# First version of a hand-synchronised five-engine kernel for conditioned channel mixing, a squared-ReLU and latent-expert FFN, LayerNorm and residual

A Trainium2 kernel in raw Bass, reviewed for correctness before it was run.

## The reference

~~~python
import numpy as np
import jax
import jax.numpy as jnp
def _softmax(x, axis=-1):
    return jax.nn.softmax(x, axis=axis)
def _gelu(x):
    return jax.nn.gelu(x, approximate=True)
def _silu(x):
    return jax.nn.silu(x)
def _sigmoid(x):
    return jax.nn.sigmoid(x)
def _layernorm(x, axis=-1, eps=1e-05):
    m = jnp.mean(x, axis=axis, keepdims=True)
    v = jnp.var(x, axis=axis, keepdims=True)
    return (x - m) / jnp.sqrt(v + eps)
def _scatter_add(tgt, idx, src, axis=0):
    return tgt.at[idx].add(src)
def _segment_sum(src, seg, n):
    return jax.ops.segment_sum(src, seg, n)
kernel_name = 'mk_adaln_ffn_d1_seqx_r8_42eab4'
def setup_inputs(seed: int=0):
    np.random.seed(seed)
    _w = jnp.asarray
    def _rec_inputs():
        import jax
        import jax.numpy as jnp
        _rk = jax.random.key(seed)
        x = -0.000125 + 0.9999 * jax.random.normal(jax.random.fold_in(_rk, 1), (64, 32, 512), jnp.float32)
        _lenS = 32 - jax.random.randint(jax.random.fold_in(_rk, 7), (64,), 0, max(1, 32 // 4) + 1, jnp.int32)
        _lenS2 = 32 - jax.random.randint(jax.random.fold_in(_rk, 8), (64,), 0, max(1, 32 // 4) + 1, jnp.int32)
        cond_128 = 0.0061147 + 1.02565 * jax.random.normal(jax.random.fold_in(_rk, 11), (64, 128), jnp.float32)
        return (x, cond_128)
    x, cond_128 = _rec_inputs()
    def _L0_cond_setup():
        import jax, jax.numpy as jnp
        import numpy as np
        K = 8
        T = 1.0
        D_EMBD = 128
        IN_C = 32
        OUT_C = 32
        BS = 32
        H = 512
        HID = 128
        key = jax.random.key(seed)
        ks = jax.random.split(key, 10)
        s = lambda fan_in: 1.0 / np.sqrt(fan_in)
        return {'x': jax.random.normal(ks[0], (BS, IN_C, H), dtype=jnp.float32), 'embedding': jax.random.normal(ks[1], (BS, D_EMBD), dtype=jnp.float32), 'W0': jax.random.normal(ks[2], (D_EMBD, HID), dtype=jnp.float32) * s(D_EMBD), 'b0': jnp.zeros((HID,), dtype=jnp.float32), 'W1': jax.random.normal(ks[3], (HID, HID), dtype=jnp.float32) * s(HID), 'b1': jnp.zeros((HID,), dtype=jnp.float32), 'W2': jax.random.normal(ks[4], (HID, K), dtype=jnp.float32) * s(HID), 'b2': jnp.zeros((K,), dtype=jnp.float32), 'weight': jax.random.normal(ks[5], (K, OUT_C, IN_C, 1), dtype=jnp.float32) * s(IN_C), 'bias_k': jax.random.normal(ks[6], (K, OUT_C), dtype=jnp.float32) * 0.1}
    _L0_cond_all = _L0_cond_setup()
    _L0_cond_in = {k: v for k, v in _L0_cond_all.items() if k in ('W0', 'b0', 'W1', 'b1', 'W2', 'b2', 'weight', 'bias_k')}
    del _L0_cond_all
    def _L0_ffn_setup():
        import jax, jax.numpy as jnp
        import numpy as np
        HID, INT, LAT, NE, K = (512, 1024, 256, 8, 2)
        LN_EPS = 1e-05
        def _layernorm(x, gamma, beta):
            mu = jnp.mean(x, axis=-1, keepdims=True)
            var = jnp.var(x, axis=-1, keepdims=True)
            return (x - mu) * jax.lax.rsqrt(var + LN_EPS) * gamma + beta
        key = jax.random.key(seed)
        ks = jax.random.split(key, 8)
        s = lambda d: 1.0 / np.sqrt(d)
        return {'hidden_states': jax.random.normal(ks[0], (4, 256, HID), jnp.float32), 'gate_w': jax.random.normal(ks[1], (HID, NE), jnp.float32) * s(HID), 'up_w': jax.random.normal(ks[2], (HID, INT), jnp.float32) * s(HID), 'down_w': jax.random.normal(ks[3], (INT, HID), jnp.float32) * s(INT), 'fc1_w': jax.random.normal(ks[4], (HID, LAT), jnp.float32) * s(HID), 'fc2_w': jax.random.normal(ks[5], (LAT, HID), jnp.float32) * s(LAT), 'expert_w': jax.random.normal(ks[6], (LAT, LAT), jnp.float32), 'ln_gamma': jnp.ones((HID,), jnp.float32), 'ln_beta': jnp.zeros((HID,), jnp.float32)}
    _L0_ffn_all = _L0_ffn_setup()
    _L0_ffn_in = {k: v for k, v in _L0_ffn_all.items() if k in ('gate_w', 'up_w', 'down_w', 'fc1_w', 'fc2_w', 'expert_w', 'ln_gamma', 'ln_beta')}
    del _L0_ffn_all
    return {'x': x, 'cond_128': cond_128, 'L0_cond_W0': _L0_cond_in['W0'], 'L0_cond_b0': _L0_cond_in['b0'], 'L0_cond_W1': _L0_cond_in['W1'], 'L0_cond_b1': _L0_cond_in['b1'], 'L0_cond_W2': _L0_cond_in['W2'], 'L0_cond_b2': _L0_cond_in['b2'], 'L0_cond_weight': _L0_cond_in['weight'], 'L0_cond_bias_k': _L0_cond_in['bias_k'], 'L0_ffn_gate_w': _L0_ffn_in['gate_w'], 'L0_ffn_up_w': _L0_ffn_in['up_w'], 'L0_ffn_down_w': _L0_ffn_in['down_w'], 'L0_ffn_fc1_w': _L0_ffn_in['fc1_w'], 'L0_ffn_fc2_w': _L0_ffn_in['fc2_w'], 'L0_ffn_expert_w': _L0_ffn_in['expert_w'], 'L0_ffn_ln_gamma': _L0_ffn_in['ln_gamma'], 'L0_ffn_ln_beta': _L0_ffn_in['ln_beta']}
def reference(x, cond_128, L0_cond_W0, L0_cond_b0, L0_cond_W1, L0_cond_b1, L0_cond_W2, L0_cond_b2, L0_cond_weight, L0_cond_bias_k, L0_ffn_gate_w, L0_ffn_up_w, L0_ffn_down_w, L0_ffn_fc1_w, L0_ffn_fc2_w, L0_ffn_expert_w, L0_ffn_ln_gamma, L0_ffn_ln_beta):
    import jax
    import jax.numpy as jnp
    def _L0_cond_ref(x, embedding, W0, b0, W1, b1, W2, b2, weight, bias_k):
        import jax, jax.numpy as jnp
        import numpy as np
        K = 8
        T = 1.0
        D_EMBD = 128
        IN_C = 32
        OUT_C = 32
        BS = 32
        H = 512
        HID = 128
        h = jax.nn.gelu(embedding @ W0 + b0, approximate=False)
        h = jax.nn.gelu(h @ W1 + b1, approximate=False)
        att = jax.nn.softmax((h @ W2 + b2) / T, axis=-1)
        agg_w = jnp.einsum('bk,koi->boi', att, weight[..., 0])
        agg_b = att @ bias_k
        out = jnp.einsum('boi,bih->boh', agg_w, x) + agg_b[:, :, None]
        return out
    def _L0_ffn_ref(hidden_states, gate_w, up_w, down_w, fc1_w, fc2_w, expert_w, ln_gamma, ln_beta):
        import jax, jax.numpy as jnp
        import numpy as np
        HID, INT, LAT, NE, K = (512, 1024, 256, 8, 2)
        LN_EPS = 1e-05
        def _layernorm(x, gamma, beta):
            mu = jnp.mean(x, axis=-1, keepdims=True)
            var = jnp.var(x, axis=-1, keepdims=True)
            return (x - mu) * jax.lax.rsqrt(var + LN_EPS) * gamma + beta
        logits = jnp.einsum('bsh,he->bse', hidden_states, gate_w)
        routing_weights, selected_experts = jax.lax.top_k(logits, K)
        h = jax.nn.relu(jnp.einsum('bsh,hi->bsi', hidden_states, up_w)) ** 2
        shared_out = jnp.einsum('bsi,ih->bsh', h, down_w)
        x_latent = jnp.einsum('bsh,hl->bsl', hidden_states, fc1_w)
        expert_out = jnp.einsum('bsl,lm->bsm', x_latent, expert_w)
        moe_out = expert_out * jnp.sum(routing_weights, axis=-1, keepdims=True)
        routed_out = jnp.einsum('bsl,lh->bsh', moe_out, fc2_w)
        return _layernorm(shared_out + routed_out, ln_gamma, ln_beta)
    x = x + _L0_ffn_ref(_L0_cond_ref(x, cond_128, L0_cond_W0, L0_cond_b0, L0_cond_W1, L0_cond_b1, L0_cond_W2, L0_cond_b2, L0_cond_weight, L0_cond_bias_k), L0_ffn_gate_w, L0_ffn_up_w, L0_ffn_down_w, L0_ffn_fc1_w, L0_ffn_fc2_w, L0_ffn_expert_w, L0_ffn_ln_gamma, L0_ffn_ln_beta)
    return x
_drawn_inputs = setup_inputs
def setup_inputs(seed=0):
    import zlib
    import numpy as np
    out = dict(_drawn_inputs(seed))
    spreads = {'L0_cond_b0': (0.0, 0.1),
     'L0_cond_b1': (0.0, 0.1),
     'L0_cond_b2': (0.0, 0.1),
     'L0_ffn_ln_gamma': (1.0, 0.2),
     'L0_ffn_ln_beta': (0.0, 0.1)}
    factors = {}
    for name, (base, spread) in spreads.items():
        noise = np.random.default_rng([zlib.crc32(name.encode()), seed]).standard_normal(out[name].shape)
        drawn = base * np.exp(spread * noise) if base else spread * noise
        out[name] = jnp.asarray(drawn.astype(out[name].dtype))
    for name, factor in factors.items():
        out[name] = (out[name] * factor).astype(out[name].dtype)
    return out
~~~

## The kernel

A first version; none has passed the check yet.

The kernel computes the conditioning MLP and softmax once, and builds per-batch 32×32 mixing matrices as block-diagonal 128×128 tiles. It folds expert_w·fc2 into one matrix, then streams 2048 tokens in four blocks of 512. Large products use float32r hi/lo splits with three matmuls each, so accuracy stays close to fp32. Weights stay resident in SBUF, the middle blocks run in per-engine loops, and all ordering is by explicit semaphores. The next block's mixing overlaps the current block's down projection, and Pool computes x+beta and the inverse deviation.

~~~python
import concourse.bass as bass
from concourse import mybir
from contextlib import ExitStack
def adaln_ffn_kernel(
    nc: bass.Bass,
    x: bass.AP,
    cond: bass.AP,
    W0: bass.AP,
    b0: bass.AP,
    W1: bass.AP,
    b1: bass.AP,
    W2: bass.AP,
    b2: bass.AP,
    weight: bass.AP,
    bias_k: bass.AP,
    gate_w: bass.AP,
    up_w: bass.AP,
    down_w: bass.AP,
    fc1_w: bass.AP,
    fc2_w: bass.AP,
    expert_w: bass.AP,
    gamma: bass.AP,
    beta: bass.AP,
    out: bass.AP,
):
    fp32 = mybir.dt.float32
    f32r = mybir.dt.float32r
    ALU = mybir.AluOpType
    ACT = mybir.ActivationFunctionType
    AX = mybir.AxisListType
    NB, C, HID = x.shape
    D = cond.shape[1]
    K = W2.shape[1]
    NE = gate_w.shape[1]
    INT = up_w.shape[1]
    LAT = fc1_w.shape[1]
    P = 128
    G = P // C
    NT = NB // G
    TB = 4
    TOK = TB * P
    NBLK = NT // TB
    HC, IC, LC = HID // P, INT // P, LAT // P
    EPS = 1e-5
    WB = 4
    UPC = INT // 4
    DNC = IC // 4
    SC = 512
    UP_BANK = [m % WB for m in range(IC)]
    LAT_BANK = [0, 1]
    GATE_BANK = 2
    MIX_BANK = [3, 0, 2, 3]
    TOP_BANK = 1
    x_v = x.rearrange("(n g) c h -> (g c) n h", g=G)
    out_v = out.rearrange("(n g) c h -> (g c) n h", g=G)
    up_v = up_w.rearrange("(k p) n -> p k n", p=P)
    down_v = down_w.rearrange("(k p) n -> p k n", p=P)
    fc1_v = fc1_w.rearrange("(k p) n -> p k n", p=P)
    fc2_v = fc2_w.rearrange("(k p) n -> p k n", p=P)
    expert_v = expert_w.rearrange("(k p) n -> p k n", p=P)
    gate_v = gate_w.rearrange("(k p) n -> p k n", p=P)
    ctx = ExitStack()
    with ctx:
        def sb(name, shape, dt=fp32):
            return ctx.enter_context(nc.sbuf_tensor(name, shape, dt))
        def sem(name):
            return ctx.enter_context(nc.semaphore(name))
        up_hi = sb("up_hi", [P, HC, INT], f32r)
        up_lo = sb("up_lo", [P, HC, INT], f32r)
        down_hi = sb("down_hi", [P, IC, HID], f32r)
        down_lo = sb("down_lo", [P, IC, HID], f32r)
        fc1_hi = sb("fc1_hi", [P, HC, LAT], f32r)
        fc1_lo = sb("fc1_lo", [P, HC, LAT], f32r)
        q_hi = sb("q_hi", [P, LC, HID], f32r)
        q_lo = sb("q_lo", [P, LC, HID], f32r)
        gate_hl = sb("gate_hl", [P, HC, P], f32r)
        h_hi = sb("h_hi", [P, HC, TOK], f32r)
        h_lo = sb("h_lo", [P, HC, TOK], f32r)
        sq_hi = sb("sq_hi", [P, IC, TOK], f32r)
        sq_lo = sb("sq_lo", [P, IC, TOK], f32r)
        lat_hi = sb("lat_hi", [P, LC, TOK], f32r)
        lat_lo = sb("lat_lo", [P, LC, TOK], f32r)
        x_cur = sb("x_cur", [P, TB, HID])
        h_full = sb("h_full", [P, 2, TOK])
        relu_sq = sb("relu_sq", [P, 2, TOK])
        y_buf = sb("y_buf", [P, 2, HID])
        late = sb("late", [P, IC * HID])
        up_raw = late[:, :].rearrange("p (k n) -> p k n", k=HC)
        down_raw = late[:, :].rearrange("p (k n) -> p k n", k=IC)
        x_beta = late[:, 0:TB * HID].rearrange("p (t n) -> p t n", t=TB)
        out_buf = late[:, TB * HID:2 * TB * HID].rearrange("p (t n) -> p t n", t=TB)
        top8 = sb("top8", [P, TB, NE])
        top2 = sb("top2", [P, TB])
        stats = sb("stats", [P, 6])
        mv = sb("mv", [P, 2])
        rstd = sb("rstd", [P, 1])
        agg = sb("agg", [P, NT, C])
        mix = sb("mix", [P, TB, P])
        agg_b = sb("agg_b", [P, NB * C])
        gamma_b = sb("gamma_b", [P, HID])
        beta_b = sb("beta_b", [P, HID])
        fc1_raw = sb("fc1_raw", [P, HC, LAT])
        fc2_raw = sb("fc2_raw", [P, LC, HID])
        expert_raw = sb("expert_raw", [P, LC, LAT])
        gate_sb = expert_raw[0:2 * NE, :, :].rearrange("p k n -> p (k n)")
        expert_T = sb("expert_T", [P, LC, LAT])
        gate_raw = sb("gate_raw", [P, HC, NE])
        cond_in = sb("cond_in", [NB, D])
        cond_T = sb("cond_T", [D, NB])
        w0_sb = sb("w0_sb", [D, D])
        w1_sb = sb("w1_sb", [D, D])
        w2_sb = sb("w2_sb", [D, K])
        b0_sb = sb("b0_sb", [D, 1])
        b1_sb = sb("b1_sb", [D, 1])
        b2_sb = sb("b2_sb", [1, K])
        weight_sb = relu_sq[0:K, :, :].rearrange("k a n -> k (a n)")
        bias_sb = sb("bias_sb", [K, C])
        hid1 = sb("hid1", [D, NB])
        hid2 = sb("hid2", [D, NB])
        att = sb("att", [NB, K])
        att_T = sb("att_T", [K, NB])
        neg_max = sb("neg_max", [NB, 1])
        exp_sum = sb("exp_sum", [NB, 1])
        exp_inv = sb("exp_inv", [NB, 1])
        att_bias = y_buf[0:K, :, :]
        ident = sb("ident", [P, P])
        pick = sb("pick", [2 * NE, NE])
        ones = sb("ones", [K, P])
        half = sb("half", [P, 1])
        warm = sb("warm", [P, 1])
        ps = ctx.enter_context(nc.psum_tensor("ps", [P, 8, TOK], fp32))
        EMB = ps[:, 4, 0:NB]
        H1 = ps[:, 4, 64:64 + NB]
        H2 = ps[:, 4, 128:128 + NB]
        LOGIT = ps[0:NB, 4, 192:192 + K]
        ATT_T = ps[0:K, 4, 256:256 + NB]
        EXP_T = ps[:, 5, :].rearrange("p (c n) -> p c n", c=LC)
        Q = [ps[:, 6, :], ps[:, 7, :]]
        AGG = ps[:, 1, :].rearrange("p (c b) -> p c b", b=NB)
        AGG_B_BANK = [5, 4, 6, 7]
        def agg_src(q, g, tiles):
            return AGG[q * C:(q + 1) * C, :, g:tiles * G:G]
        def agg_part(g, q):
            return agg[g * C:(g + 1) * C, :, q:C:G].rearrange("i n c -> i c n")
        def mix_part(g, q):
            return mix[g * C:(g + 1) * C, :, g * C + q:(g + 1) * C:G].rearrange("i t c -> i c t")
        def shared(t):
            return ps[:, 4 + t % 2, :]
        def routed(t):
            return ps[:, 6 + t % 2, :]
        cond_loaded = sem("cond_loaded")
        w0_loaded = sem("w0_loaded")
        w1_loaded = sem("w1_loaded")
        mix_loaded = sem("mix_loaded")
        expert_loaded = sem("expert_loaded")
        fc2_loaded = sem("fc2_loaded")
        x_loaded = sem("x_loaded")
        up_loaded = [sem(f"up_loaded{i}") for i in range(4)]
        fc1_loaded = sem("fc1_loaded")
        gate_loaded = sem("gate_loaded")
        down_loaded = [sem(f"down_loaded{i}") for i in range(4)]
        affine_loaded = sem("affine_loaded")
        stored = [sem(f"stored{t}") for t in range(TB)]
        zeroed = sem("zeroed")
        const_ready = sem("const_ready")
        dve_const = sem("dve_const")
        emb_done = sem("emb_done")
        emb_copied = sem("emb_copied")
        expT_done = sem("expT_done")
        expT_copied = sem("expT_copied")
        h1_done = sem("h1_done")
        gelu_done = sem("gelu_done")
        h2_done = sem("h2_done")
        logit_done = sem("logit_done")
        max_done = sem("max_done")
        exp_done = sem("exp_done")
        inv_done = sem("inv_done")
        att_done = sem("att_done")
        attT_done = sem("attT_done")
        attT_copied = sem("attT_copied")
        agg_done = sem("agg_done")
        q_done = sem("q_done")
        q_hi_ready = sem("q_hi_ready")
        q_lo_ready = sem("q_lo_ready")
        attb_ready = sem("attb_ready")
        aggb_done = sem("aggb_done")
        aggb_copied = sem("aggb_copied")
        mix0_act = sem("mix0_act")
        mix0_dve = sem("mix0_dve")
        agg_act = sem("agg_act")
        agg_dve = sem("agg_dve")
        up_hi_ready = sem("up_hi_ready")
        up_lo_ready = sem("up_lo_ready")
        fc1_hi_ready = sem("fc1_hi_ready")
        fc1_lo_ready = sem("fc1_lo_ready")
        gate_hi_ready = sem("gate_hi_ready")
        gate_lo_ready = sem("gate_lo_ready")
        down_hi_ready = sem("down_hi_ready")
        down_lo_ready = sem("down_lo_ready")
        mix_ready = sem("mix_ready")
        mix_done = sem("mix_done")
        h_ready = sem("h_ready")
        h_hi_ready = sem("h_hi_ready")
        h_lo_ready = sem("h_lo_ready")
        up_done = sem("up_done")
        relu_done = sem("relu_done")
        square_done = sem("square_done")
        sq_hi_ready = sem("sq_hi_ready")
        sq_lo_ready = sem("sq_lo_ready")
        lat_done = sem("lat_done")
        lat_hi_ready = sem("lat_hi_ready")
        lat_lo_ready = sem("lat_lo_ready")
        gate_done = sem("gate_done")
        gate_copied = sem("gate_copied")
        logits_done = sem("logits_done")
        top8_done = sem("top8_done")
        top2_done = sem("top2_done")
        routed_done = sem("routed_done")
        scaled_done = sem("scaled_done")
        shared_done = sem("shared_done")
        y_done = sem("y_done")
        stats_done = sem("stats_done")
        mv_done = sem("mv_done")
        rstd_done = sem("rstd_done")
        gamma_done = sem("gamma_done")
        final_done = sem("final_done")
        xbeta_ready = sem("xbeta_ready")
        block = ctx.enter_context(nc.Block())
        @block.sync
        def _(sp):
            sp.dma_start(cond_in[:, :], cond).then_inc(cond_loaded, 16)
            sp.dma_start(w0_sb[:, :], W0).then_inc(w0_loaded, 16)
            sp.dma_start(w1_sb[:, :], W1).then_inc(w1_loaded, 16)
            sp.dma_start(expert_raw[:, :, :], expert_v).then_inc(expert_loaded, 16)
            sp.dma_start(fc2_raw[:, :, :], fc2_v).then_inc(fc2_loaded, 16)
            sp.dma_start(x_cur[:, :, :], x_v[:, 0:TB, :]).then_inc(x_loaded, 16)
            for i in range(4):
                sp.dma_start(up_raw[:, :, i * UPC:(i + 1) * UPC],
                             up_v[:, :, i * UPC:(i + 1) * UPC]).then_inc(up_loaded[i], 16)
            sp.dma_start(fc1_raw[:, :, :], fc1_v).then_inc(fc1_loaded, 16)
            sp.dma_start(gate_raw[:, :, :], gate_v).then_inc(gate_loaded, 16)
            sp.dma_start(gamma_b[:, :], gamma.partition_broadcast(P)).then_inc(affine_loaded, 16)
            sp.dma_start(beta_b[:, :], beta.partition_broadcast(P)).then_inc(affine_loaded, 16)
            sp.wait_ge(up_hi_ready, 4)
            sp.wait_ge(up_lo_ready, 4)
            for i in range(4):
                sp.dma_start(down_raw[:, i * DNC:(i + 1) * DNC, :],
                             down_v[:, i * DNC:(i + 1) * DNC, :]).then_inc(down_loaded[i], 16)
            def load_next_x(b):
                sp.wait_ge(mix_done, HC * (b + 1))
                sp.wait_ge(xbeta_ready, b + 1)
                sp.dma_start(x_cur[:, :, :], x_v[:, bass.ds((b + 1) * TB, TB), :]).then_inc(x_loaded, 16)
            def store_block(b):
                for t in range(TB):
                    sp.wait_ge(final_done, TB * b + t + 1)
                    sp.dma_start(out_v[:, bass.ds(b * TB + t, 1), :],
                                 out_buf[:, t:t + 1, :]).then_inc(stored[t], 16)
            with sp.Fori(0, NBLK - 1) as b:
                load_next_x(b)
                store_block(b)
            store_block(NBLK - 1)
            for t in range(TB):
                sp.wait_ge(stored[t], 16 * NBLK)
        @block.gpsimd
        def _(pool):
            nc.gpsimd.memset(ident[:, :], 0.0).then_inc(zeroed, 1)
            nc.gpsimd.memset(pick[:, :], 0.0).then_inc(zeroed, 1)
            pool.wait_ge(zeroed, 2)
            nc.gpsimd.affine_select(out=ident[:, :], in_=ident[:, :], compare_op=ALU.not_equal, fill=1.0,
                                    base=0, pattern=[[-1, P]], channel_multiplier=1).then_inc(const_ready, 1)
            nc.gpsimd.affine_select(out=pick[:, :], in_=pick[:, :], compare_op=ALU.not_equal, fill=1.0,
                                    base=0, pattern=[[-1, NE]], channel_multiplier=1).then_inc(zeroed, 1)
            pool.wait_ge(zeroed, 3)
            nc.gpsimd.affine_select(out=pick[:, :], in_=pick[:, :], compare_op=ALU.not_equal, fill=1.0,
                                    base=-NE, pattern=[[-1, NE]], channel_multiplier=1).then_inc(const_ready, 1)
            nc.gpsimd.memset(mix[:, :, :], 0.0).then_inc(const_ready, 1)
            nc.gpsimd.memset(half[:, :], -0.5).then_inc(const_ready, 1)
            pool.wait_ge(attT_copied, 1)
            pool.wait_ge(mix_loaded, 64)
            for i in range(NBLK):
                nb = SC // C
                if i >= 2:
                    pool.wait_ge(aggb_done, i - 1)
                nc.gpsimd.tensor_tensor(
                    att_bias[:, i % 2, :].rearrange("k (b o) -> k b o", o=C),
                    att_T[:, i * nb:(i + 1) * nb].unsqueeze(2).to_broadcast([K, nb, C]),
                    bias_sb[:, :].unsqueeze(1).to_broadcast([K, nb, C]), ALU.mult).then_inc(attb_ready, 1)
            pool.wait_ge(agg_act, 2 * G)
            pool.wait_ge(agg_dve, 2 * G)
            def next_mix(b):
                pool.wait_ge(mix_done, HC * (b + 1))
                pool.wait_ge(xbeta_ready, b + 1)
                for g in range(G):
                    if g > 0:
                        pool.wait_ge(mix_ready, G * b + g)
                    r = slice(g * C, (g + 1) * C)
                    nc.gpsimd.tensor_copy(mix[r, :, r], agg[r, bass.ds((b + 1) * TB, TB), :]).then_inc(mix_ready, 1)
            def x_plus_beta(b):
                pool.wait_ge(x_loaded, 16 * (b + 1))
                pool.wait_ge(final_done, TB * b)
                nc.gpsimd.tensor_tensor(x_beta, x_cur[:, :, :],
                                        beta_b[:, :].unsqueeze(1).to_broadcast([P, TB, HID]),
                                        ALU.add).then_inc(xbeta_ready, 1)
            def inverse_deviations(b):
                for t in range(TB):
                    pool.wait_ge(mv_done, 2 * (TB * b + t + 1))
                    nc.gpsimd.tensor_tensor(rstd[:, :], mv[:, 1:2], half[:, :], ALU.pow).then_inc(rstd_done, 1)
            pool.wait_ge(affine_loaded, 32)
            pool.wait_ge(down_hi_ready, 4)
            pool.wait_ge(down_lo_ready, 4)
            with pool.Fori(0, NBLK - 1) as b:
                x_plus_beta(b)
                next_mix(b)
                pool.wait_ge(mix_ready, G * (b + 1))
                inverse_deviations(b)
            x_plus_beta(NBLK - 1)
            inverse_deviations(NBLK - 1)
        @block.scalar
        def _(act):
            act.dma_start(b0_sb[:, :], b0.unsqueeze(1)).then_inc(w0_loaded, 16)
            act.dma_start(b1_sb[:, :], b1.unsqueeze(1)).then_inc(w1_loaded, 16)
            act.dma_start(w2_sb[:, :], W2).then_inc(mix_loaded, 16)
            act.dma_start(b2_sb[:, :], b2.unsqueeze(0)).then_inc(mix_loaded, 16)
            act.dma_start(weight_sb, weight.rearrange("k o i u -> k (o i u)")).then_inc(mix_loaded, 16)
            act.dma_start(bias_sb[:, :], bias_k).then_inc(mix_loaded, 16)
            act.wait_ge(dve_const, 1)
            nc.scalar.activation(warm[:, :], warm[:, :], ACT.Gelu)
            act.wait_ge(w0_loaded, 32)
            act.wait_ge(h1_done, 1)
            nc.scalar.activation(hid1[:, :], H1, ACT.Gelu, bias=b0_sb[:, :]).then_inc(gelu_done, 1)
            act.wait_ge(w1_loaded, 32)
            act.wait_ge(h2_done, 1)
            nc.scalar.activation(hid2[:, :], H2, ACT.Gelu, bias=b1_sb[:, :]).then_inc(gelu_done, 1)
            act.wait_ge(logit_done, 1)
            act.wait_ge(max_done, 1)
            nc.scalar.activation(att[:, :], LOGIT, ACT.Exp, bias=neg_max[:, :],
                                 accum_out=exp_sum[:, :]).then_inc(exp_done, 1)
            def split_up(i):
                cols = slice(i * UPC, (i + 1) * UPC)
                act.wait_ge(up_loaded[i], 16)
                nc.scalar.copy(up_hi[:, :, cols], up_raw[:, :, cols]).then_inc(up_hi_ready, 1)
            def q_high(lc):
                act.wait_ge(q_done, lc + 1)
                nc.scalar.copy(q_hi[:, lc, :], Q[lc]).then_inc(q_hi_ready, 1)
            def agg_bias(i):
                act.wait_ge(aggb_done, i + 1)
                nc.scalar.copy(agg_b[:, i * SC:(i + 1) * SC], ps[:, AGG_B_BANK[i], :]).then_inc(aggb_copied, 1)
            def mix_high(b):
                for c in range(HC):
                    act.wait_ge(h_ready, HC * b + c + 1)
                    nc.scalar.copy(h_hi[:, c, :], h_full[:, c % 2, :]).then_inc(h_hi_ready, 1)
            q_high(0)
            split_up(0)
            act.wait_ge(const_ready, 3)
            act.wait_ge(agg_done, 1)
            for q in (0, 1):
                for g in range(G):
                    nc.scalar.copy(mix_part(g, q), agg_src(q, g, TB)).then_inc(mix0_act, 1)
            agg_bias(0)
            for q in (0, 1):
                for g in range(G):
                    nc.scalar.copy(agg_part(g, q), agg_src(q, g, NT)).then_inc(agg_act, 1)
            mix_high(0)
            split_up(1)
            q_high(1)
            split_up(2)
            split_up(3)
            for i in range(1, NBLK):
                agg_bias(i)
            act.wait_ge(fc1_loaded, 16)
            nc.scalar.copy(fc1_hi[:, :, :], fc1_raw[:, :, :]).then_inc(fc1_hi_ready, 1)
            act.wait_ge(gate_loaded, 16)
            act.wait_ge(dve_const, 2)
            nc.scalar.copy(gate_hl[:, :, 0:NE], gate_raw[:, :, :]).then_inc(gate_hi_ready, 1)
            def relu_square(b, m):
                act.wait_ge(up_done, IC * b + m + 1)
                act.wait_ge(sq_lo_ready, IC * b + max(m - 1, 0))
                nc.scalar.activation(relu_sq[:, m % 2, :], ps[:, UP_BANK[m], :], ACT.Relu).then_inc(relu_done, 1)
                act.wait_ge(relu_done, IC * b + m + 1)
                nc.scalar.activation(relu_sq[:, m % 2, :], relu_sq[:, m % 2, :], ACT.Square).then_inc(square_done, 1)
            def latent_gate(b):
                for lc in range(LC):
                    act.wait_ge(lat_done, LC * b + lc + 1)
                    nc.scalar.copy(lat_hi[:, lc, :], ps[:, LAT_BANK[lc], :]).then_inc(lat_hi_ready, 1)
                act.wait_ge(gate_done, b + 1)
                nc.scalar.copy(gate_sb, ps[0:2 * NE, GATE_BANK, :]).then_inc(gate_copied, 1)
            def scale_routed(b):
                act.wait_ge(top2_done, b + 1)
                for t in range(TB):
                    act.wait_ge(routed_done, TB * b + t + 1)
                    act.wait_ge(final_done, TB * b + max(t - 1, 0))
                    nc.scalar.mul(y_buf[:, t % 2, :], routed(t), top2[:, t:t + 1]).then_inc(scaled_done, 1)
            def down_high(i):
                ks = slice(i * DNC, (i + 1) * DNC)
                act.wait_ge(down_loaded[i], 16)
                nc.scalar.copy(down_hi[:, ks, :], down_raw[:, ks, :]).then_inc(down_hi_ready, 1)
            for m in range(IC):
                relu_square(0, m)
                if m % 2 == 1:
                    down_high(m // 2)
            latent_gate(0)
            mix_high(1)
            scale_routed(0)
            with act.Fori(1, NBLK - 1) as b:
                for m in range(IC):
                    relu_square(b, m)
                latent_gate(b)
                mix_high(b + 1)
                scale_routed(b)
            for m in range(IC):
                relu_square(NBLK - 1, m)
            latent_gate(NBLK - 1)
            scale_routed(NBLK - 1)
        @block.vector
        def _(dve):
            nc.vector.memset(warm[:, :], 0.0).then_inc(dve_const, 1)
            nc.vector.memset(gate_hl[:, :, :].bitcast(mybir.dt.uint32), 0).then_inc(dve_const, 1)
            nc.vector.memset(ones[:, :], 1.0).then_inc(dve_const, 1)
            dve.wait_ge(emb_done, 1)
            nc.vector.tensor_copy(cond_T[:, :], EMB).then_inc(emb_copied, 1)
            dve.wait_ge(expT_done, 1)
            nc.vector.tensor_copy(expert_T[:, :, :], EXP_T).then_inc(expT_copied, 1)
            dve.wait_ge(logit_done, 1)
            nc.vector.tensor_reduce(neg_max[:, :], LOGIT, AX.X, ALU.max, negate=True).then_inc(max_done, 1)
            dve.wait_ge(exp_done, 1)
            nc.vector.reciprocal(exp_inv[:, :], exp_sum[:, :]).then_inc(inv_done, 1)
            dve.wait_ge(inv_done, 1)
            nc.vector.tensor_scalar(att[:, :], att[:, :], exp_inv[:, :], None, ALU.mult).then_inc(att_done, 1)
            dve.wait_ge(attT_done, 1)
            nc.vector.tensor_copy(att_T[:, :], ATT_T).then_inc(attT_copied, 1)
            def split_up(i):
                cols = slice(i * UPC, (i + 1) * UPC)
                dve.wait_ge(up_hi_ready, i + 1)
                nc.vector.tensor_tensor(up_lo[:, :, cols], up_raw[:, :, cols],
                                        up_hi[:, :, cols].bitcast(fp32), ALU.subtract).then_inc(up_lo_ready, 1)
            def q_low(lc):
                dve.wait_ge(q_hi_ready, lc + 1)
                nc.vector.tensor_tensor(q_lo[:, lc, :], Q[lc], q_hi[:, lc, :].bitcast(fp32),
                                        ALU.subtract).then_inc(q_lo_ready, 1)
            def mix_bias(b, c):
                dve.wait_ge(mix_done, HC * b + c + 1)
                dve.wait_ge(h_hi_ready, HC * b + max(c - 1, 0))
                dve.wait_ge(h_lo_ready, HC * b + max(c - 1, 0))
                nc.vector.tensor_tensor(h_full[:, c % 2, :], ps[:, MIX_BANK[c], :],
                                        agg_b[:, bass.ds(b * TOK, TOK)], ALU.add).then_inc(h_ready, 1)
            def mix_low(b, c):
                dve.wait_ge(h_hi_ready, HC * b + c + 1)
                nc.vector.tensor_tensor(h_lo[:, c, :], h_full[:, c % 2, :], h_hi[:, c, :].bitcast(fp32),
                                        ALU.subtract).then_inc(h_lo_ready, 1)
            def mix_block(b):
                mix_bias(b, 0)
                for c in range(HC):
                    if c + 1 < HC:
                        mix_bias(b, c + 1)
                    mix_low(b, c)
            dve.wait_ge(const_ready, 3)
            dve.wait_ge(agg_done, 1)
            for q in (2, 3):
                for g in range(G):
                    nc.vector.tensor_copy(mix_part(g, q), agg_src(q, g, TB)).then_inc(mix0_dve, 1)
            for q in (2, 3):
                for g in range(G):
                    nc.vector.tensor_copy(agg_part(g, q), agg_src(q, g, NT)).then_inc(agg_dve, 1)
            q_low(0)
            split_up(0)
            dve.wait_ge(aggb_copied, 1)
            mix_block(0)
            split_up(1)
            q_low(1)
            split_up(2)
            split_up(3)
            dve.wait_ge(fc1_hi_ready, 1)
            nc.vector.tensor_tensor(fc1_lo[:, :, :], fc1_raw[:, :, :], fc1_hi[:, :, :].bitcast(fp32),
                                    ALU.subtract).then_inc(fc1_lo_ready, 1)
            dve.wait_ge(gate_hi_ready, 1)
            nc.vector.tensor_tensor(gate_hl[:, :, NE:2 * NE], gate_raw[:, :, :],
                                    gate_hl[:, :, 0:NE].bitcast(fp32), ALU.subtract).then_inc(gate_lo_ready, 1)
            dve.wait_ge(aggb_copied, NBLK)
            def split_square(b, m):
                dve.wait_ge(square_done, IC * b + m + 1)
                nc.vector.tensor_copy(sq_hi[:, m, :], relu_sq[:, m % 2, :]).then_inc(sq_hi_ready, 1)
                dve.wait_ge(sq_hi_ready, IC * b + m + 1)
                nc.vector.tensor_tensor(sq_lo[:, m, :], relu_sq[:, m % 2, :], sq_hi[:, m, :].bitcast(fp32),
                                        ALU.subtract).then_inc(sq_lo_ready, 1)
            def latent_low(b):
                for lc in range(LC):
                    dve.wait_ge(lat_hi_ready, LC * b + lc + 1)
                    nc.vector.tensor_tensor(lat_lo[:, lc, :], ps[:, LAT_BANK[lc], :],
                                            lat_hi[:, lc, :].bitcast(fp32), ALU.subtract).then_inc(lat_lo_ready, 1)
            def top_two(b):
                dve.wait_ge(gate_lo_ready, 1)
                dve.wait_ge(logits_done, b + 1)
                for t in range(TB):
                    nc.vector.max(out=top8[:, t, :], in_=ps[:, TOP_BANK, t * NE:(t + 1) * NE]).then_inc(top8_done, 1)
                dve.wait_ge(top8_done, TB * (b + 1))
                nc.vector.tensor_tensor(top2[:, :], top8[:, :, 0], top8[:, :, 1], ALU.add).then_inc(top2_done, 1)
            def normalise(b, t):
                n = TB * b + t + 1
                y = y_buf[:, t % 2, :]
                dve.wait_ge(scaled_done, n)
                dve.wait_ge(shared_done, n)
                nc.vector.tensor_tensor(y, shared(t), y, ALU.add).then_inc(y_done, 1)
                dve.wait_ge(y_done, n)
                nc.vector.bn_stats(out=stats[:, :], in_=y).then_inc(stats_done, 1)
                dve.wait_ge(affine_loaded, 32)
                dve.wait_ge(stats_done, n)
                nc.vector.bn_aggr(out=mv[:, :], in_=stats[:, :]).then_inc(mv_done, 1)
                dve.wait_ge(mv_done, 2 * n - 1)
                nc.vector.tensor_scalar(mv[:, 1:2], mv[:, 1:2], EPS, None, ALU.add).then_inc(mv_done, 1)
                nc.vector.scalar_tensor_tensor(out=y, in0=y, scalar=mv[:, 0:1], in1=gamma_b[:, :],
                                               op0=ALU.subtract, op1=ALU.mult).then_inc(gamma_done, 1)
                dve.wait_ge(gamma_done, n)
                dve.wait_ge(rstd_done, n)
                dve.wait_ge(xbeta_ready, b + 1)
                dve.wait_ge(stored[t], 16 * b)
                nc.vector.scalar_tensor_tensor(out=out_buf[:, t, :], in0=y, scalar=rstd[:, :],
                                               in1=x_beta[:, t, :], op0=ALU.mult,
                                               op1=ALU.add).then_inc(final_done, 1)
            def down_low(i):
                ks = slice(i * DNC, (i + 1) * DNC)
                dve.wait_ge(down_hi_ready, i + 1)
                nc.vector.tensor_tensor(down_lo[:, ks, :], down_raw[:, ks, :], down_hi[:, ks, :].bitcast(fp32),
                                        ALU.subtract).then_inc(down_lo_ready, 1)
            for m in range(IC):
                split_square(0, m)
                if m % 2 == 1:
                    down_low(m // 2)
            latent_low(0)
            mix_bias(1, 0)
            mix_bias(1, 1)
            top_two(0)
            mix_low(1, 0)
            mix_bias(1, 2)
            mix_low(1, 1)
            mix_bias(1, 3)
            mix_low(1, 2)
            mix_low(1, 3)
            for t in range(TB):
                normalise(0, t)
            with dve.Fori(1, NBLK - 1) as b:
                for m in range(IC):
                    split_square(b, m)
                latent_low(b)
                mix_bias(b + 1, 0)
                mix_bias(b + 1, 1)
                top_two(b)
                mix_low(b + 1, 0)
                mix_bias(b + 1, 2)
                mix_low(b + 1, 1)
                mix_bias(b + 1, 3)
                mix_low(b + 1, 2)
                mix_low(b + 1, 3)
                for t in range(TB):
                    normalise(b, t)
            for m in range(IC):
                split_square(NBLK - 1, m)
            latent_low(NBLK - 1)
            top_two(NBLK - 1)
            for t in range(TB):
                normalise(NBLK - 1, t)
        @block.tensor
        def _(pe):
            pe.wait_ge(const_ready, 1)
            pe.wait_ge(cond_loaded, 16)
            nc.tensor.transpose(EMB, cond_in[:, :], ident[0:NB, 0:NB]).then_inc(emb_done, 1)
            pe.wait_ge(expert_loaded, 16)
            for l in range(LC):
                for m in range(LC):
                    last = nc.tensor.transpose(EXP_T[:, m, l * P:(l + 1) * P],
                                               expert_raw[:, l, m * P:(m + 1) * P], ident[:, :])
            last.then_inc(expT_done, 1)
            pe.wait_ge(emb_copied, 1)
            pe.wait_ge(w0_loaded, 32)
            nc.tensor.matmul(H1, w0_sb[:, :], cond_T[:, :], start=True, stop=True).then_inc(h1_done, 1)
            pe.wait_ge(w1_loaded, 32)
            pe.wait_ge(gelu_done, 1)
            nc.tensor.matmul(H2, w1_sb[:, :], hid1[:, :], start=True, stop=True).then_inc(h2_done, 1)
            pe.wait_ge(mix_loaded, 64)
            pe.wait_ge(dve_const, 3)
            pe.wait_ge(gelu_done, 2)
            nc.tensor.matmul(LOGIT, hid2[:, :], w2_sb[:, :], start=True, stop=False)
            nc.tensor.matmul(LOGIT, ones[0:1, 0:NB], b2_sb[:, :], start=False, stop=True).then_inc(logit_done, 1)
            def fold_expert(lc):
                for m in range(LC):
                    last = nc.tensor.matmul(Q[lc], expert_T[:, m, lc * P:(lc + 1) * P], fc2_raw[:, m, :],
                                            start=(m == 0), stop=(m == LC - 1))
                last.then_inc(q_done, 1)
            pe.wait_ge(expT_copied, 1)
            pe.wait_ge(fc2_loaded, 16)
            fold_expert(0)
            pe.wait_ge(att_done, 1)
            nc.tensor.transpose(ATT_T, att[:, :], ident[0:NB, 0:NB]).then_inc(attT_done, 1)
            pe.wait_ge(attT_copied, 1)
            for c in range(C // G):
                last = nc.tensor.matmul(AGG[:, c, :], weight_sb[:, c * P:(c + 1) * P], att_T[:, :],
                                        start=True, stop=True)
            last.then_inc(agg_done, 1)
            def sum_bias(i):
                pe.wait_ge(attb_ready, i + 1)
                nc.tensor.matmul(ps[:, AGG_B_BANK[i], :], ones[:, :], att_bias[:, i % 2, :],
                                 start=True, stop=True).then_inc(aggb_done, 1)
            def mix_chunk(b, c):
                for t in range(TB):
                    last = nc.tensor.matmul(ps[:, MIX_BANK[c], t * P:(t + 1) * P],
                                            x_cur[:, t, c * P:(c + 1) * P], mix[:, t, :], start=True, stop=True)
                last.then_inc(mix_done, 1)
            sum_bias(0)
            fold_expert(1)
            pe.wait_ge(x_loaded, 16)
            pe.wait_ge(mix0_act, 2 * G)
            pe.wait_ge(mix0_dve, 2 * G)
            mix_chunk(0, 0)
            mix_chunk(0, 1)
            mix_chunk(0, 2)
            pe.wait_ge(h_ready, 1)
            mix_chunk(0, 3)
            sum_bias(1)
            pe.wait_ge(q_lo_ready, 2)
            sum_bias(2)
            sum_bias(3)
            def three_products(dst, a_hi, a_lo, b_hi, b_lo, first, last):
                nc.tensor.matmul(dst, a_hi, b_hi, start=first, stop=False)
                nc.tensor.matmul(dst, a_hi, b_lo, start=False, stop=False)
                return nc.tensor.matmul(dst, a_lo, b_hi, start=False, stop=last)
            def up_product(b, first_block=False):
                for m in range(IC):
                    cols = slice(m * P, (m + 1) * P)
                    if first_block and m % 2 == 0:
                        pe.wait_ge(up_lo_ready, m * P // UPC + 1)
                    if m == 1:
                        pe.wait_ge(top2_done, b)
                        if first_block:
                            pe.wait_ge(agg_act, 2 * G)
                            pe.wait_ge(agg_dve, 2 * G)
                    if m >= WB:
                        pe.wait_ge(relu_done, IC * b + m - WB + 1)
                    for c in range(HC):
                        if m == 0:
                            pe.wait_ge(h_hi_ready, HC * b + c + 1)
                            pe.wait_ge(h_lo_ready, HC * b + c + 1)
                        last = three_products(ps[:, UP_BANK[m], :], up_hi[:, c, cols], up_lo[:, c, cols],
                                              h_hi[:, c, :], h_lo[:, c, :], c == 0, c == HC - 1)
                    last.then_inc(up_done, 1)
            def latent_product(b):
                for lc in range(LC):
                    cols = slice(lc * P, (lc + 1) * P)
                    pe.wait_ge(relu_done, IC * b + WB + lc + 1)
                    for c in range(HC):
                        last = three_products(ps[:, LAT_BANK[lc], :], fc1_hi[:, c, cols], fc1_lo[:, c, cols],
                                              h_hi[:, c, :], h_lo[:, c, :], c == 0, c == HC - 1)
                    last.then_inc(lat_done, 1)
            def gate_product(b):
                pe.wait_ge(relu_done, IC * b + WB + LC + 1)
                for c in range(HC):
                    nc.tensor.matmul(ps[:, GATE_BANK, :], gate_hl[:, c, :], h_hi[:, c, :],
                                     start=(c == 0), stop=False)
                    last = nc.tensor.matmul(ps[:, GATE_BANK, :], gate_hl[:, c, :], h_lo[:, c, :],
                                            start=False, stop=(c == HC - 1))
                last.then_inc(gate_done, 1)
            def logits_to_rows(b):
                pe.wait_ge(lat_lo_ready, LC * b + 2)
                pe.wait_ge(gate_copied, b + 1)
                for t in range(TB):
                    last = nc.tensor.matmul(ps[:, TOP_BANK, t * NE:(t + 1) * NE],
                                            gate_sb[:, t * P:(t + 1) * P], pick[:, :],
                                            start=True, stop=True)
                last.then_inc(logits_done, 1)
            def down_product(b, first_block=False):
                for t in range(TB):
                    rows = slice(t * P, (t + 1) * P)
                    pe.wait_ge(y_done, TB * b + max(t - 1, 0))
                    for lc in range(LC):
                        if t == 0:
                            pe.wait_ge(lat_hi_ready, LC * b + lc + 1)
                            pe.wait_ge(lat_lo_ready, LC * b + lc + 1)
                        last = three_products(routed(t), lat_hi[:, lc, rows], lat_lo[:, lc, rows],
                                              q_hi[:, lc, :], q_lo[:, lc, :], lc == 0, lc == LC - 1)
                    last.then_inc(routed_done, 1)
                    for m in range(IC):
                        if t == 0:
                            if first_block and m % DNC == 0:
                                pe.wait_ge(down_lo_ready, m // DNC + 1)
                            pe.wait_ge(sq_lo_ready, IC * b + m + 1)
                        last = three_products(shared(t), sq_hi[:, m, rows], sq_lo[:, m, rows],
                                              down_hi[:, m, :], down_lo[:, m, :], m == 0, m == IC - 1)
                    last.then_inc(shared_done, 1)
            def block_of(b, first_block=False, last_block=False):
                up_product(b, first_block)
                if first_block:
                    pe.wait_ge(fc1_lo_ready, 1)
                latent_product(b)
                if first_block:
                    pe.wait_ge(gate_lo_ready, 1)
                gate_product(b)
                if last_block:
                    logits_to_rows(b)
                else:
                    pe.wait_ge(x_loaded, 16 * (b + 2))
                    pe.wait_ge(mix_ready, G * (b + 1))
                    pe.wait_ge(relu_done, IC * (b + 1))
                    mix_chunk(b + 1, 0)
                    pe.wait_ge(lat_lo_ready, LC * b + 1)
                    mix_chunk(b + 1, 1)
                    logits_to_rows(b)
                    mix_chunk(b + 1, 2)
                    pe.wait_ge(h_ready, HC * (b + 1) + 1)
                    mix_chunk(b + 1, 3)
                down_product(b, first_block)
            block_of(0, first_block=True)
            with pe.Fori(1, NBLK - 1) as b:
                block_of(b)
            block_of(NBLK - 1, last_block=True)
_INS = ['x', 'cond_128', 'L0_cond_W0', 'L0_cond_b0', 'L0_cond_W1', 'L0_cond_b1', 'L0_cond_W2', 'L0_cond_b2',
        'L0_cond_weight', 'L0_cond_bias_k', 'L0_ffn_gate_w', 'L0_ffn_up_w', 'L0_ffn_down_w', 'L0_ffn_fc1_w',
        'L0_ffn_fc2_w', 'L0_ffn_expert_w', 'L0_ffn_ln_gamma', 'L0_ffn_ln_beta']
_OUTS = [((64, 32, 512), 'float32')]
def kernel(**inputs):
    import numpy as _np
    import concourse.bacc as _bacc
    from concourse import mybir as _mybir
    from concourse.bass_utils import run_bass_kernel_spmd as _run
    nc = _bacc.Bacc("TRN2", target_bir_lowering=False, num_devices=1)
    arrays, args = {}, []
    for name in _INS:
        a = _np.ascontiguousarray(inputs[name])
        arrays[f"in_{name}_dram"] = a
        args.append(nc.dram_tensor(f"in_{name}_dram", a.shape, _mybir.dt.from_np(a.dtype), kind="ExternalInput").ap())
    for i, (shape, dtype) in enumerate(_OUTS):
        dt = _mybir.dt.from_np(_np.dtype(dtype))
        args.append(nc.dram_tensor(f"out_{i}_dram", shape, dt, kind="ExternalOutput").ap())
    adaln_ffn_kernel(nc, *args)
    r = _run(nc, [arrays], core_ids=[0])
    got = tuple(r.results[0][f"out_{i}_dram"] for i in range(len(_OUTS)))
    return got[0]
~~~

## The check

The check is the build for the chip, then a run in the instruction-level simulator with its race detector on. The run must end, and the outputs must be finite and agree with the reference within bounds. The ways it can end:

A. it passes
B. a data race: two accesses to the same memory (SBUF, PSUM or DRAM) that nothing orders, a PSUM bank conflict among them
C. a semaphore race: a wait that different increments can meet, or an increment or clear that is not ordered with a wait and can change what the wait sees
D. deadlock or hang: instructions wait on each other for ever, whether the build finds the cycle, the simulator stops, or the run times out
E. NaN or inf turns up in an output or on the way
F. wrong values: finite, but they differ from the reference by more than the check allows
G. a read of memory that was never written or still holds another tile's data, or an access out of bounds
H. the build refuses the kernel: no space, an operand or instruction that the hardware rules do not allow, or a check of the builder such as low-precision accumulation
I. the chip stops the program with an error

## The review, before the run

Sizes: NB=64, NT=16, NBLK=4, HC=4, IC=8, LC=2, TOK=512.

**Space.** The SBUF tensors sum to about 211,024 bytes per partition. The Trainium skill's SBUF page leaves about 208 KiB (212,992), so it fits with under 2 KB spare. `ps` takes exactly all eight PSUM banks. About 86 semaphores are used.

**PSUM banks.**
- Bank 4 carries EMB, H1, H2, LOGIT and ATT_T in turn. Each step waits for the previous reader (`emb_copied`, `gelu_done` 1 and 2, `att_done`).
- Bank 0 takes mix chunk 1, then up m=0. PE waits only `h_lo_ready >= 4b+1`, but DVE issues `mix_bias(b,1)` before `mix_low(b,0)`, so the read is complete.
- Bank 1: up m=1 waits `top2_done >= b`, plus `agg_act` and `agg_dve` = 8 in block 0.
- Up m≥4 waits for relu m−4. Latent and gate wait for relu 5, 6 and 7, and the next mix chunk 0 for relu 8.
- `logits_to_rows` waits `lat_lo_ready` 2b+2 and `gate_copied`. Mix chunk 2 reuses bank 2 after that.
- Banks 4–7 in `down_product`: y_done ≥ 4b+t−1 means shared and routed of t−2 are read.
- AGG in bank 1 is read by ACT (partitions 0–63) and DVE (64–127) at once. The Trainium skill's PSUM page makes a collision per bank × 32-partition quadrant, so this is legal. A bank-only detector would object.

**Reused SBUF.**
- `late`: the down DMA waits `up_hi_ready` and `up_lo_ready` 4. Pool writes x_beta after `down_hi_ready` and `down_lo_ready` 4. DVE reaches out_buf through `xbeta_ready`, then `stored[t] >= 16*b`.
- `x_cur`: reloaded after `mix_done` 4(b+1) and `xbeta_ready` b+1.
- `h_hi`, `sq_hi`, `lat_hi`: the next writer depends on a PE product issued after the last read.
- `relu_sq`, `y_buf`, `h_full`: two slots, each wait count equal to the use two earlier.
- weight_sb, att_bias and gate_sb aliases are dead, or ordered through PE, before reuse.
- `rstd`, `mv`: Pool's write n+1 needs mv_done 2(n+1), which DVE issues after final n. The next `bn_aggr` follows `rstd_done` n.
- `half` has no direct wait, but later Pool work feeds attb_ready → PE → DVE → mv_done back to Pool.
- `pick` reaches PE through `mix0_act`, since ACT waited `const_ready` 3.

**Counts.** Per block: relu, square and sq 8; mv 8; mix, h and final 4; lat 2; gate 1. `mix_ready` totals 4(b+1) before chunk b+1. x_loaded reaches 64, and each `stored[t]` reaches 64. Shared DMA semaphores are waited at full totals (32, 64, 32). No two x loads or same-slot stores overlap.

**Deadlock.** The tightest chain is block 0: mix chunk 1 ← Pool `next_mix` ← x_plus_beta(0) ← down_lo 4 ← split_square(0,7) ← up products. Nothing there needs block 1. In block b, PE's third row group needs normalise(b,0), which follows `mix_high(b+1)`; those chunks are issued earlier on PE.

**Layout and numerics.** AGG[q·32+i, c, b] is weight row o=4c+q, and `agg_part` and `mix_part` place it at column q::4. agg_b index b·512+t·128+g·32+o matches the mixing columns and x's (g c) rows. Expert folding and top-2 scaling commute. `pick` adds the gate's hi and lo rows. bn_stats covers 512 elements, and variance gets EPS before the power. Three products lose only lo·lo.

**Uninitialised reads.** mix and gate_hl are fully cleared. Every other tile is fully written over the range that is read.

**Least trusted.** First, `memset(gate_hl[:, :, :].bitcast(mybir.dt.uint32), 0)`: it fills columns 16–127 of a float32r stationary operand. A build rule that wants every float32r operand produced as float32r could refuse it, though zero needs no rounding. Second, `ALU.pow` on Pool, whose support no line here proves. Third, the shared AGG bank. None of the three is a traced fault.

A 0.70, B 0.07, C 0.02, D 0.03, E 0.01, F 0.04, G 0.02, H 0.10, I 0.01.

Forecast: A.

## The result

The version passed the check.

## Why

The version passed, so the build accepted every operand. The simulator and its race detector also found nothing on this run. The riskiest places hold for the following reasons.

**Bank 0 between mixing and the up product.** `MIX_BANK = [3, 0, 2, 3]` puts chunk 1 in bank 0, where up m=0 makes its first write after waiting on the mixing for `h_hi_ready` and `h_lo_ready` ≥ 4b+1. That is enough because DVE issues `mix_bias(b, 1)` before `mix_low(b, 0)`, in `mix_block` and again in the loop body. A count of 4b+1 therefore means bank 0 has been read. Earlier waits on PE cover the same read: before the up product of block 0 it waits for `q_lo_ready` 2, which DVE raises after `mix_block(0)`, and in later blocks the `y_done` waits of the preceding `down_product` come after DVE's whole mixing. Banks 2 and 3 are covered because m=0 waits for all four chunks before m=2 and m=3 start.

**The banks late in a block.** Chunk 0 of block b+1 takes bank 3 after `pe.wait_ge(relu_done, IC * (b + 1))`. Chunk 1 takes bank 0 after `pe.wait_ge(lat_lo_ready, LC * b + 1)`. Chunk 2 takes bank 2 after the wait on `gate_copied` in `logits_to_rows`. Chunk 3 returns to bank 3 after `pe.wait_ge(h_ready, HC * (b + 1) + 1)`. Without the `lat_lo_ready` wait, chunk 1 would race with DVE's read of the first latent half. Bank 1 is safe at m=1 because `top2_done` ≥ b means the previous block's logits have been read; in block 0 the waits on `agg_act` and `agg_dve` cover AGG.

**`late`, used three times.** It holds the raw up weights, then the raw down weights, then `x_beta` and `out_buf`. SP waits for four counts of `up_hi_ready` and four of `up_lo_ready` before loading the down weights. Pool waits for four of each down count before its first `x_beta` write. `out_buf` is guarded by `xbeta_ready` and `dve.wait_ge(stored[t], 16 * b)`. `x_beta` covers the first two of the four raw down slices; DVE, which writes `out_buf` over the last two, has split them earlier and, before that write, waits for `y_done`, which is raised after those splits.

**`x_cur`.** The reload waits for both `mix_done` ≥ 4(b+1) and `xbeta_ready` ≥ b+1, one for each reader. Dropping the second would race with Pool's read.

**Two-slot buffers.** For t=2, `scale_routed` waits for `final_done` ≥ 4b+1, the last use of slot 0. `relu_sq` and `h_full` use the same "two earlier" count. PE's `y_done` wait protects the routed banks as well, because DVE's sum for a tile first waits for `scaled_done`.

**Deadlock.** The first `x_plus_beta` needs all four `down_low` splits, which need the up products of block 0. PE issues those products before it waits for `x_loaded` 32. SP issues the reload before `store_block(0)`. No link in this chain needs a later block.

**Semaphore counts.** DMAs that can be in flight together share a semaphore only where the wait is for the full total: 32 on `w0_loaded` and on `w1_loaded`, 64 on `mix_loaded`, 32 on `affine_loaded`.

**Numerics.** Of the four hi/lo terms, `three_products` drops only lo·lo. The two gate halves are re-added through `pick`. Only the sum of the top two logits is used, so a near-tie cannot cause a jump. The `q::4` placement in `agg_part` and `mix_part` matches weight row o = 4c+q.

The pass shows that the build took the bitcast memset of `gate_hl` and the Pool `ALU.pow`. It gives no error margin, and no run with a wait removed is shown. The slips above are derived from the code and were not run.

## On a chip

The Trainium skill's page on PSUM reports that two engines in different quadrants of one bank ran clean on trn2, which supports the simultaneous ACT and DVE reads of AGG in bank 1. Nothing shown settles how float32r rounding, the Gelu and Exp tables, or Pool's `ALU.pow` compare on silicon with the simulator. Actual timing on the chip is open too.

## The review in hindsight

The forecast of A was right. What decided it was following the PSUM banks through their successive tenants and matching waits to readers, though the review does not list the prologue tenants of banks 5 to 7. The bank 0 line shows this: "DVE issues `mix_bias(b,1)` before `mix_low(b,0)`, so the read is complete". A wait that looks one count short is closed there by program order on another engine.

The SBUF sum of 211,024 bytes against 212,992 was worked out correctly, and the deadlock chain was followed to its end.

The three least trusted places were the `gate_hl` memset, `ALU.pow` on Pool and the shared AGG bank. Each was named as unproven and none was turned into a fault without a trace. All three got through, so the 0.10 on H was a fair reserve for build rules that the code cannot show. One slip stands out in the steps that carried the verdict, and it did no harm: the bank 0 line says that PE waits "only" on `h_lo_ready`, while `h_hi_ready`, `q_lo_ready` and the earlier `y_done` waits stand before that write too.

## What to carry to other kernels

When a kernel is synchronised by hand and reuses PSUM banks for different stages, list each bank's tenants in order and find, for every handover, the count that proves the last read is done. A wait that looks one short may be covered by an earlier wait on the same engine, or by another compute engine's program order that places the needed read before the counted instruction, so check both in the prologue and in the loop body alike. DMA completions need not follow issue order, so across DMAs do not argue from issue order alone. For a buffer with several readers, look for a wait that covers each reader before it is refilled. Count PSUM conflicts per bank and 32-partition quadrant.
